# A change to a kernel

A Trainium2 kernel in raw Bass. Each change is traced through the code before it is run; then its result is given, and at the end why.

## The inputs

From the reference program:

~~~python
kernel_name = 'mk_xattn_seq_d2_seqx_r4_96f1b7'
~~~

The reference program's inputs, by name, type and shape:

~~~text
x: float32 [8, 256, 256]
ctx_1024: float32 [8, 256, 256]
L0_xattn_mmha_wq: float32 [256, 256]
L0_xattn_mmha_wq_b: float32 [256]
L0_xattn_mmha_wk: float32 [256, 256]
L0_xattn_mmha_wk_b: float32 [256]
L0_xattn_mmha_wv: float32 [256, 256]
L0_xattn_mmha_wv_b: float32 [256]
L0_xattn_mmha_wo: float32 [256, 256]
L0_xattn_mmha_wo_b: float32 [256]
L0_xattn_mha_wq: float32 [256, 256]
L0_xattn_mha_wq_b: float32 [256]
L0_xattn_mha_wk: float32 [256, 256]
L0_xattn_mha_wk_b: float32 [256]
L0_xattn_mha_wv: float32 [256, 256]
L0_xattn_mha_wv_b: float32 [256]
L0_xattn_mha_wo: float32 [256, 256]
L0_xattn_mha_wo_b: float32 [256]
L0_xattn_ln1_g: float32 [256]
L0_xattn_ln1_b: float32 [256]
L0_xattn_ln2_g: float32 [256]
L0_xattn_ln2_b: float32 [256]
L0_xattn_ln3_g: float32 [256]
L0_xattn_ln3_b: float32 [256]
L0_xattn_ffn_w1: float32 [256, 1024]
L0_xattn_ffn_b1: float32 [1024]
L0_xattn_ffn_w2: float32 [1024, 256]
L0_xattn_ffn_b2: float32 [256]
L1_xattn_sa_wq: float32 [256, 256]
L1_xattn_sa_bq: float32 [256]
L1_xattn_sa_wk: float32 [256, 256]
L1_xattn_sa_bk: float32 [256]
L1_xattn_sa_wv: float32 [256, 256]
L1_xattn_sa_bv: float32 [256]
L1_xattn_sa_wo: float32 [256, 256]
L1_xattn_sa_bo: float32 [256]
L1_xattn_ca_wq: float32 [256, 256]
L1_xattn_ca_bq: float32 [256]
L1_xattn_ca_wk: float32 [256, 256]
L1_xattn_ca_bk: float32 [256]
L1_xattn_ca_wv: float32 [256, 256]
L1_xattn_ca_bv: float32 [256]
L1_xattn_ca_wo: float32 [256, 256]
L1_xattn_ca_bo: float32 [256]
L1_xattn_ln1_g: float32 [256]
L1_xattn_ln1_b: float32 [256]
L1_xattn_ln2_g: float32 [256]
L1_xattn_ln2_b: float32 [256]
L1_xattn_ln3_g: float32 [256]
L1_xattn_ln3_b: float32 [256]
L1_xattn_router_w: float32 [256, 8]
L1_xattn_router_b: float32 [8]
L1_xattn_e_w1: float32 [8, 256, 1024]
L1_xattn_e_b1: float32 [8, 1024]
L1_xattn_e_w2: float32 [8, 1024, 256]
L1_xattn_e_b2: float32 [8, 256]
~~~

## The kernel

This version passes the check below. Parts that the changes do not touch are left out, as marked.

~~~python
from contextlib import ExitStack
import numpy as np
import concourse.bass as bass
from concourse import mybir
F32 = mybir.dt.float32
F32R = mybir.dt.float32r
BF16 = mybir.dt.bfloat16
U32 = mybir.dt.uint32
I32 = mybir.dt.int32
ALU = mybir.AluOpType
ACT = mybir.ActivationFunctionType
AX_X = mybir.AxisListType.X
P = 128
B, S, D = 8, 256, 256
H, DK = 16, 16
FF, E = 1024, 8
TILES = S // P
KC = D // P
FC = FF // P
HPC = H // KC
LANES = 4
TURNS = B // LANES
CALLS = 4
NCALL = CALLS * LANES
ALL_TILES = B * TILES
# ... lines 26 to 28 left out
GROUP = 256
GT = GROUP // P
TOP = 2
REGION = 2 * B * S
EXPERT_TILES = REGION // GROUP
SLOT_TILES = (TOP * B * S + E * (GROUP - 1)) // GROUP
assert SLOT_TILES % 2 == 1
PAIRS = SLOT_TILES // 2
PLACES = SLOT_TILES + 2
X_TILES = E * EXPERT_TILES + 1
WRITTEN_AT_FIRST = 16
FFN, FINAL = "ffn", "final"
LAG = {"scalar": {"ctx": 1, "T": 0.5, "q": 1, "k": 1, "v": 1, "out_T": 0.5, "up": 0.7, "head": 0.3, "shift": 0.5, "final_T": 0.5},
       "vector": {"max": 0.5, "q": 1.7, "k": 1.7, "wo": 1.2, "down": 2, "turn": 0.5, "out": 0.6, "ln": 1.3, "apply": 3, "router": 0.5},
       "gpsimd": {"T": 1, "ln": 1.4},
       "sync": {"ctx": 2, "q": 2, "k": 2, "shift": 1, "store": 1}}
MAX_PACE = 0.75
CAUSAL = (True, False, True, False)
def plan_slot(s):
    steps = []
    if 0 <= s - 3 < NCALL:
        c, lane = divmod(s - 3, LANES)
        steps += [(0.9, "weigh", lane, (c, 3)), (1.3, "out", lane, (c, 1)), (2.5, "turn", lane, c), (3.5, "out_T", lane, c), (5, "wo", lane, c)]
        if c == 1:
            steps += [(5.5, "ln", lane, FFN), (5.5, "apply", lane, FFN), (9.2, "T", lane, FFN)]
            steps += [(10.2 + j, "up", lane, j) for j in range(FC // 2)]
# ... lines 55 to 61 stand in the diff
            steps += [(1, "ctx", lane, 0)]
        if s == 0:
            steps += [(0, "ln", lane, c), (0, "apply", lane, c)]
        steps += [(1.5, "T", lane, c), (4, "q", lane, c), (6.5, "k", lane, c), (9, "v", lane, c)]
    if s + 1 < NCALL and (s + 1) // LANES != 2:
        c, lane = divmod(s + 1, LANES)
        steps += [(5.5, "ln", lane, c), (5.5, "apply", lane, c)]
    if 0 <= s - 1 < NCALL:
        c, lane = divmod(s - 1, LANES)
        steps += [(MAX_PACE * h, "max", lane, (c, h)) for h in range(H)]
        steps += [(MAX_PACE * H + 1.4, "shift", lane, c)]
    if 0 <= s - 2 < NCALL:
        c, lane = divmod(s - 2, LANES)
        steps += [(h + 0.1, "head", lane, (c, h)) for h in range(H)]
        steps += [(4 * g + 5.6, "weigh", lane, (c, g)) for g in range(3)]
        steps += [(10.7, "out", lane, (c, 0))]
# ... lines 78 to 81 left out
    for _, kind, lane, arg in STEPS:
# ... lines 83 to 86 left out
WORK_BANKS = 2
FREE_AT_FIRST = 1
USES = {"ctx": 1, "T": 1, "q": 1, "k": 1, "v": 1, "shift": 1, "turn": 2, "out_T": 1, "wo": 1, "up": 1, "down": 1, "final_T": 1, "router": 1, "rank": 1}
def count_work():
    uses, n = {}, 0
    for _, kind, lane, arg in STEPS:
# ... lines 93 to 96 left out
WORK, WORK_TOTAL, WORK_PER_BANK = count_work()
def build(nc, t, out):
    with ExitStack() as ctx:
        def sb(name, shape, dt=F32):
            return ctx.enter_context(nc.sbuf_tensor(name, shape, dt))
        x_rows = nc.dram_tensor("x_rows", [B, S, D], F32).ap()
        slots_x = nc.dram_tensor("slots_x", [X_TILES * GROUP, D], F32).ap()
        ident = sb("ident", [P, P])
        minus_half = sb("minus_half", [P, TILES])
        eps = sb("eps", [P, TILES])
        top = sb("top", [P, ALL_TILES, E])
        slot_of = sb("slot_of", [P, TOP, ALL_TILES], U32)
        next_slot = sb("next_slot", [P, E])
        attention_part(nc, t, x_rows, slots_x, ident, minus_half, eps, top, slot_of, next_slot)
        moe_part(nc, t, out, x_rows, slots_x, ident, minus_half, top, slot_of, next_slot)
def attention_part(nc, t, x_rows, slots_x, ident, minus_half, eps, top, slot_of, next_slot):
    with ExitStack() as ctx:
        def sb(name, shape, dt=F32):
            return ctx.enter_context(nc.sbuf_tensor(name, shape, dt))
        def ring(n, name, shape, dt=F32):
            return [sb(f"{name}{i}", shape, dt) for i in range(n)]
        def psum(name):
            return ctx.enter_context(nc.psum_tensor(name, [P, 512], F32))
        def sem(name):
            return ctx.enter_context(nc.semaphore(name))
        wq = [sb(f"wq{c}", [P, KC, D]) for c in range(CALLS)]
        wk = [sb(f"wk{c}", [P, KC, D]) for c in range(CALLS)]
        wv = [sb(f"wv{c}", [P, KC, D]) for c in range(CALLS)]
        wo = [sb(f"wo{c}", [P, KC, D]) for c in range(CALLS)]
        w1 = sb("w1", [P, KC, FF])
        w2 = sb("w2", [P, FC, D])
# ... lines 128 to 136 left out
        post = {3: "L1_xattn_ln1", FINAL: "L1_xattn_ln2"}
        gain = {k: sb(f"gain_{k}", [P, D]) for k in post}
        shift = {k: sb(f"shift_{k}", [P, D]) for k in post}
# ... lines 140 to 142 left out
        x = ring(LANES, "x", [P, TILES, D])
        cT = ring(LANES, "cT", [P, KC, S])
        q_stack = ring(3, "q_stack", [P, HPC, S], F32R)
        k_stack = ring(3, "k_stack", [P, HPC, S], F32R)
        v = ring(3, "v", [P, TILES, H, 2 * DK])
        ctx_in = ring(2, "ctx_in", [P, TILES, D])
        h = ring(2, "h", [P, TILES, D])
        hT = ring(2, "hT", [P, KC, S])
        u = ring(2, "u", [P, H // 4, S])
        q_hi, q_lo, k_hi, k_lo = (sb(n, [P, KC, S], F32R) for n in ("q_hi", "q_lo", "k_hi", "k_lo"))
        zeros = sb("zeros", [P, S])
        router_w = sb("router_w", [P, KC, E])
        router_b = sb("router_b", [P, E])
        iota_e = sb("router_iota", [P, E])
        before = sb("before", [P, P], BF16)
        ones = sb("ones", [P, P], BF16)
        logits = sb("logits", [P, TILES, E])
        ordered = sb("ordered", [P, TILES, E])
        index = sb("index", [P, TILES, E], U32)
        index_f = sb("index_f", [P, TILES, TOP])
        chosen = [sb(f"chosen{i}", [P, TILES, E]) for i in range(TOP)]
        both = sb("both", [P, TILES * E], BF16)
# ... lines 165 to 170 stand in the diff
        probs = ring(8, "probs", [P, TILES * S])
        inv_sum = sb("inv_sum", [P, TILES, H])
        o = sb("o", [P, TILES, D])
        oT = sb("oT", [P, KC, S])
        hidden = sb("hidden", [P, FC, S])
# ... lines 176 to 179 left out
        centred = sb("centred", [P, TILES, D])
        raw_q = [hidden[:, 2 * c:2 * c + 2, :] for c in range(CALLS)]
# ... lines 182 to 192 left out
        x_in = [sem(f"x_in{i}") for i in range(LANES)]
        ctx_loaded = [sem(f"ctx_loaded{i}") for i in range(2)]
        work_full = sem("work_full")
        work_free = [sem(f"work_free{i}") for i in range(WORK_BANKS)]
# ... lines 197 to 210 left out
        s1_free = [sem(f"s1_free{i}") for i in range(2)]
        s2_full = sem("s2_full")
        probs_ready = sem("probs_ready")
        weighed = [sem(f"weighed{i}") for i in range(2)]
        u_ready = [sem(f"u_ready{i}") for i in range(2)]
# ... lines 216 to 219 left out
        hidden_ready = sem("hidden_ready")
        final_T_ready = sem("final_T_ready")
        both_ready = sem("both_ready")
# ... lines 223 to 228 stand in the diff
            return it * TOTAL[kind] + PLACE[kind, lane, arg] + 1
        def filled(it, kind, lane, arg, j=0):
            return it * WORK_TOTAL + WORK[kind, lane, arg, j][0] + 1
        def bank(kind, lane, arg, j=0):
            return work[WORK[kind, lane, arg, j][1]]
        def freed(kind, lane, arg, j=0):
            return work_free[WORK[kind, lane, arg, j][1]]
        def bank_uses(it, kind, lane, arg, j=0):
            _, b, k = WORK[kind, lane, arg, j]
            return it * WORK_PER_BANK[b] + k + FREE_AT_FIRST
        def call(it, n):
            return it * NCALL + n
        def run(it, step, lag):
            own = [(at + lag.get(kind, 0), kind, lane, arg) for at, kind, lane, arg in STEPS if kind in step]
            for _, kind, lane, arg in sorted(own, key=lambda one: one[0]):
                step[kind](it, lane, arg)
        def exps_done(it, n, hd):
            return call(it, n) * H + hd + 1 + len(s2)
# ... lines 247 to 252 stand in the diff
        FIRST_ROWS = CALL_ROWS + 2
        REST_ROWS = (CALLS - 1) * CALL_ROWS + 2 + 2 * (len(pre) - 1) + 2 * len(post) + 2
        block = ctx.enter_context(nc.Block())
        @block.sync
        def _(sp):
            def rows_of(src, it, lane):
                return src.rearrange("b (t p) d -> p (b t) d", p=P)[:, bass.ds((it * LANES + lane) * TILES, TILES), :]
            def load_x(it, lane):
                sp.dma_start(x[lane][:], rows_of(t["x"], it, lane)).then_inc(x_in[lane], 16)
            def load_context(it, lane):
                sp.dma_start(ctx_in[lane % 2][:], rows_of(t["ctx_1024"], it, lane)).then_inc(ctx_loaded[lane % 2], 16)
            load_x(0, 0)
            load_context(0, 0)
            for c in range(CALLS):
                for w, key in ((raw_q, "q"), (raw_k, "k"), (wv, "v"), (wo, "o")):
                    sp.dma_start(w[c][:], t[layers[c].format(key)].rearrange("(k p) n -> p k n", p=P)).then_inc(loaded[c], 16)
# ... lines 269 to 276 stand in the diff
            sp.dma_start(slots_x[E * REGION:E * REGION + GROUP, :].rearrange("(g p) d -> p g d", p=P), zeros[:].unsqueeze(1).to_broadcast([P, GT, D])).then_inc(zeroed, 16)
            def stack_q(it, lane, c):
                buf = (c * LANES + lane) % 3
                sp.wait_ge(q_hi_ready, nth(it, "q", lane, c))
                for half in range(KC):
                    for row in (0, 2 * DK):
                        at = half * 64 + row
                        sp.dma_start(q_stack[buf][at:at + DK].bitcast(F32), q_hi[:, half, :].bitcast(F32)).then_inc(stacked[buf], 16)
                rows = q_stack[buf][3 * DK:3 * DK + 65:64].bitcast(F32)
                sp.dma_start(rows, zeros[0:2].unsqueeze(1).to_broadcast([2, HPC, S])).then_inc(stacked[buf], 16)
                sp.wait_ge(q_lo_ready, nth(it, "q", lane, c))
                for half in range(KC):
                    at = half * 64 + DK
                    sp.dma_start(q_stack[buf][at:at + DK].bitcast(F32), q_lo[:, half, :].bitcast(F32)).then_inc(stacked[buf], 16)
            def stack_k(it, lane, c):
                buf = (c * LANES + lane) % 3
                sp.wait_ge(k_hi_ready, nth(it, "k", lane, c))
                for half in range(KC):
                    for row in (0, DK):
                        at = half * 64 + row
                        sp.dma_start(k_stack[buf][at:at + DK].bitcast(F32), k_hi[:, half, :].bitcast(F32)).then_inc(stacked[buf], 16)
                sp.wait_ge(k_lo_ready, nth(it, "k", lane, c))
                for half in range(KC):
                    at = half * 64 + 2 * DK
                    sp.dma_start(k_stack[buf][at:at + DK].bitcast(F32), k_lo[:, half, :].bitcast(F32)).then_inc(stacked[buf], 16)
            def stack_shift(it, lane, c):
                sp.wait_ge(shift_T_ready, nth(it, "shift", lane, c))
                buf = (c * LANES + lane) % 3
                rows = q_stack[buf][3 * DK:3 * DK + 65:64].bitcast(F32)
                sp.dma_start(rows, neg_max_T[:].bitcast(F32)).then_inc(shift_stacked[buf], 16)
            def next_context(it, lane, _):
                sp.wait_ge(ctx_T_ready, nth(it, "ctx", lane, 0))
                if lane < 2:
                    load_context(it, lane + 2)
                else:
                    load_context((it + 1) % TURNS, lane - 2)
# ... lines 313 to 327 stand in the diff
        def _(pool):
            pool.memset(ident[:], 0.0)
            pool.memset(minus_half[:], -0.5)
            pool.memset(eps[:], EPS)
# ... lines 332 to 334 left out
            pool.memset(zeros[:], 0.0)
            pool.memset(ones[:], 1.0)
            pool.iota(iota_e[:], pattern=[[1, E]], base=0, channel_multiplier=0, allow_small_or_imprecise_dtypes=True)
            pool.iota(next_slot[:], pattern=[[REGION, E]], base=0, channel_multiplier=0, allow_small_or_imprecise_dtypes=True)
# ... lines 339 to 342 left out
            pool.drain()
# ... lines 344 to 348 left out
            pool.drain()
            pool.sem_inc(consts, 1)
            def inverse_root(it, lane, stage):
                pool.wait_ge(var_ready, nth(it, "ln", lane, stage))
                pool.tensor_tensor(var_eps[:], mean_var[:, :, 1], eps[:], ALU.add)
                pool.drain()
                pool.tensor_tensor(rstd[:], var_eps[:], minus_half[:], ALU.pow).then_inc(rstd_ready, 1)
            pool.wait_ge(loaded_rows, 16 * FIRST_ROWS)
            def add_bias(it, lane, stage):
                if stage == 1 and lane == 0:
                    pool.wait_ge(loaded_rest, 16 * REST_ROWS)
                pool.wait_ge(work_full, filled(it, "T", lane, stage))
                row = b2[:] if stage == FFN else bo[:, stage, :]
                pool.tensor_tensor(x[lane][:], x[lane][:], row.unsqueeze(1).to_broadcast([P, TILES, D]), ALU.add).then_inc(x_biased, 1)
            def scatter(it, lane, stage):
                pool.wait_ge(slots_ready, nth(it, "rank", lane, stage))
                pool.sem_inc(gate, 1)
# ... lines 366 to 376 stand in the diff
            def take(it, kind, lane, arg, j=0):
                pe.wait_ge(freed(kind, lane, arg, j), bank_uses(it, kind, lane, arg, j))
                return bank(kind, lane, arg, j)
            def transpose_rows(dst, src):
                for k in range(KC):
                    for i in range(TILES):
                        last = pe.transpose(dst[:, k * S + i * P:k * S + (i + 1) * P], src[:, i, k * P:(k + 1) * P], ident[:])
                return last
            def ctx_T(it, lane, _):
                pe.wait_ge(ctx_loaded[lane % 2], 16 * (it * 2 + lane // 2 + 1))
                transpose_rows(take(it, "ctx", lane, 0), ctx_in[lane % 2]).then_inc(work_full, 1)
            def rows_T(it, lane, stage):
# ... lines 389 to 391 left out
                else:
                    pe.wait_ge(h_ready, nth(it, "ln", lane, stage))
                    src = x[lane] if stage == 3 else h[lane % 2]
                transpose_rows(take(it, "T", lane, stage), src).then_inc(work_full, 1)
# ... lines 396 to 401 left out
            def project_q(it, lane, c):
                pe.wait_ge(reordered, c + 1)
                pe.wait_ge(hT_ready, nth(it, "T", lane, c))
                project(it, "q", lane, c, wq, hT[lane % 2])
            def project_k(it, lane, c):
                if not CAUSAL[c]:
                    pe.wait_ge(ctx_T_ready, nth(it, "ctx", lane, 0))
# ... lines 409 to 417 left out
            def scores_for_max(it, lane, arg):
# ... lines 419 to 422 left out
                pe.wait_ge(s1_free[hd % 2], call(it, n) * (H // 2) + hd // 2 + FREE_AT_FIRST)
# ... lines 424 to 432 left out
            def shift_T(it, lane, c):
                n = c * LANES + lane
                for i in range(2):
                    pe.wait_ge(s1_free[i], (call(it, n) + 1) * (H // 2) + FREE_AT_FIRST)
# ... lines 437 to 455 left out
            def weigh_values(it, lane, arg):
                c, g = arg
                n = c * LANES + lane
                dst, at = pv[g // 2], (g % 2) * S
                if g == 0:
                    pe.wait_ge(v_ready, nth(it, "v", lane, c))
                if g % 2 == 0:
                    pe.wait_ge(u_ready[g // 2], call(it, n) + FREE_AT_FIRST)
# ... lines 464 to 470 left out
                last.then_inc(weighed[g % 2], 1)
            def turn(it, lane, c):
                n = c * LANES + lane
                for i in range(2):
                    pe.wait_ge(u_ready[i], call(it, n) + 1 + FREE_AT_FIRST)
# ... lines 476 to 480 left out
            def out_T(it, lane, c):
                pe.wait_ge(o_ready, nth(it, "turn", lane, c))
                transpose_rows(take(it, "out_T", lane, c), o).then_inc(work_full, 1)
            def out_project(it, lane, c):
                pe.wait_ge(oT_ready, nth(it, "out_T", lane, c))
                project_rows(it, "wo", lane, c, wo[c], oT, KC)
            def final_T(it, lane, stage):
                pe.wait_ge(h_ready, nth(it, "ln", lane, stage))
                transpose_rows(take(it, "final_T", lane, stage), x[lane]).then_inc(work_full, 1)
            def router(it, lane, stage):
                pe.wait_ge(final_T_ready, nth(it, "final_T", lane, stage))
# ... lines 492 to 496 left out
            def rank(it, lane, stage):
                pe.wait_ge(both_ready, nth(it, "router", lane, stage))
# ... lines 499 to 501 left out
            def up(it, lane, j):
                if j == 0:
                    pe.wait_ge(loaded_ffn, 16 * 2)
                    pe.wait_ge(hT_ready, nth(it, "T", lane, FFN))
# ... lines 506 to 511 left out
            def down(it, lane, _):
                pe.wait_ge(hidden_ready, nth(it, "up", lane, FC // 2 - 1))
# ... lines 514 to 519 left out
        def _(act):
# ... lines 521 to 538 left out
            for k, name in post.items():
                act.dma_start(gain[k][:], t[name + "_g"].partition_broadcast(P)).then_inc(loaded_rest, 16)
                act.dma_start(shift[k][:], t[name + "_b"].partition_broadcast(P)).then_inc(loaded_rest, 16)
# ... lines 542 to 547 left out
            def ctx_T(it, lane, _):
                act.wait_ge(work_full, filled(it, "ctx", lane, 0))
                act.activation(cT[lane][:].rearrange("p k s -> p (k s)"), bank("ctx", lane, 0)[:], ACT.Copy).then_inc(freed("ctx", lane, 0), 1)
                act.drain()
                act.sem_inc(ctx_T_ready, 1)
            def rows_T(it, lane, stage):
                if stage == 1 and lane == 0:
                    act.wait_ge(loaded_rest, 16 * REST_ROWS)
                act.wait_ge(work_full, filled(it, "T", lane, stage))
                for k in range(KC):
                    dst, src = hT[lane % 2][:, k, :], bank("T", lane, stage)[:, k * S:(k + 1) * S]
                    if stage in pre:
                        last = act.activation(dst, src, ACT.Identity, bias=pre_shift[stage][:, k:k + 1], scale=pre_gain[stage][:, k:k + 1])
                    else:
                        last = act.activation(dst, src, ACT.Copy)
                last.then_inc(freed("T", lane, stage), 1)
                act.drain()
                act.sem_inc(hT_ready, 1)
            def final_T(it, lane, stage):
                act.wait_ge(work_full, filled(it, "final_T", lane, stage))
# ... lines 568 to 573 stand in the diff
                    for half in range(KC):
                        last = act.activation(dst[:, half, :], bank(kind, lane, c)[:, half * S:(half + 1) * S], ACT.Identity, bias=bias[:, c, half:half + 1])
                    last.then_inc(ready, 1)
                return step
            def shift_T(it, lane, c):
                act.wait_ge(work_full, filled(it, "shift", lane, c))
                act.activation(neg_max_T[:], bank("shift", lane, c)[0:H, 0:S], ACT.Copy).then_inc(shift_T_ready, 1)
                act.drain()
                act.sem_inc(freed("shift", lane, c), 1)
            def values(it, lane, c):
                act.wait_ge(work_full, filled(it, "v", lane, c))
                act.activation(v[(c * LANES + lane) % 3][:, :, :, 0:DK], bank("v", lane, c)[:].rearrange("p (t h d) -> p t h d", t=TILES, d=DK), ACT.Copy).then_inc(freed("v", lane, c), 1)
                act.drain()
                act.sem_inc(v_ready, 1)
            def out_T(it, lane, c):
                act.wait_ge(work_full, filled(it, "out_T", lane, c))
# ... lines 590 to 592 left out
                act.drain()
                act.sem_inc(freed("out_T", lane, c), 1)
            def up(it, lane, j):
                act.wait_ge(work_full, filled(it, "up", lane, j))
                for m in range(2):
                    f = 2 * j + m
                    act.activation(hidden[:, f, :], bank("up", lane, j)[:, m * S:(m + 1) * S], ACT.Relu, bias=b1[:, f:f + 1])
                act.drain()
                act.sem_inc(freed("up", lane, j), 1)
                act.sem_inc(hidden_ready, 1)
            def exps(it, lane, arg):
                c, hd = arg
                n = c * LANES + lane
                width = S + P if CAUSAL[c] else TILES * S
                act.wait_ge(s2_full, call(it, n) * H + hd + 1)
                if hd % 4 == 0:
                    act.wait_ge(weighed[hd // 4 % 2], call(it, n) * 2 + hd // 8 + FREE_AT_FIRST)
# ... lines 610 to 616 stand in the diff
                dve.memset(k_stack[i][:].bitcast(F32), 1.0)
                dve.memset(q_stack[i][:].bitcast(F32), 0.0)
            dve.drain()
# ... lines 620 to 627 left out
            dve.drain()
            dve.wait_ge(loaded_rows, 16 * FIRST_ROWS)
            dve.wait_ge(consts, 1)
            def norm(it, lane, stage):
                if stage == 0:
                    dve.wait_ge(x_in[lane], 16 * (it + 1))
# ... lines 634 to 636 left out
                dve.drain()
                for i in range(TILES):
                    dve.bn_aggr(mean_var[:, i, :], stats[:, i, :])
                dve.drain()
                dve.sem_inc(var_ready, 1)
            def apply_norm(it, lane, stage):
                src = x[lane]
                if stage in post:
                    for i in range(TILES):
                        dve.scalar_tensor_tensor(out=centred[:, i, :], in0=src[:, i, :], scalar=mean_var[:, i, 0:1], in1=gain[stage][:], op0=ALU.subtract, op1=ALU.mult)
                    dve.drain()
                dve.wait_ge(rstd_ready, nth(it, "ln", lane, stage))
# ... lines 649 to 654 left out
                dve.drain()
            def lo_part(kind, hi, dst, bias, hi_ready, ready):
                def step(it, lane, c):
# ... lines 658 to 663 left out
                    dve.drain()
                    dve.sem_inc(ready, 1)
                    dve.sem_inc(freed(kind, lane, c), 1)
                return step
            def row_max(it, lane, arg):
# ... lines 669 to 677 left out
                last.then_inc(s1_free[hd % 2], 1)
            def copy_out(it, lane, arg):
                c, i = arg
                n = c * LANES + lane
                dve.wait_ge(weighed[1], call(it, n) * 2 + i + 1 + FREE_AT_FIRST)
                dve.tensor_copy(u[n % 2][:, 2 * i:2 * i + 2, :].rearrange("p g s -> p (g s)"), pv[i][:]).then_inc(u_ready[i], 1)
            def normalise(it, lane, c):
                for qt in range(TILES):
# ... lines 686 to 688 left out
                    dve.drain()
                    dve.tensor_tensor(o[:, qt, :].rearrange("p (h d) -> p h d", d=DK), src[:, :, 0:DK],
                                      inv_sum[:, qt, :].unsqueeze(2).to_broadcast([P, H, DK]), ALU.mult).then_inc(freed("turn", lane, c, qt), 1)
                dve.drain()
                dve.sem_inc(o_ready, 1)
            def residual(it, kind, lane, arg, stage):
                dve.wait_ge(work_full, filled(it, kind, lane, arg))
                dve.wait_ge(x_biased, nth(it, "T", lane, stage))
                dve.tensor_tensor(x[lane][:], x[lane][:], bank(kind, lane, arg)[:].rearrange("p (t d) -> p t d", t=TILES), ALU.add).then_inc(x_ready, 1)
                dve.drain()
                dve.sem_inc(freed(kind, lane, arg), 1)
            def choose(it, lane, stage):
                dve.wait_ge(work_full, filled(it, "router", lane, stage))
                src = bank("router", lane, stage)[:, 0:TILES * E].rearrange("p (t e) -> p t e", e=E)
                dve.tensor_tensor(logits[:], src, router_b[:].unsqueeze(1).to_broadcast([P, TILES, E]), ALU.add).then_inc(freed("router", lane, stage), 1)
                dve.drain()
                for i in range(TILES):
                    dve.max(ordered[:, i, :], logits[:, i, :])
                dve.drain()
# ... lines 708 to 710 left out
                dve.drain()
                dve.tensor_copy(index_f[:], index[:, :, 0:TOP])
                dve.drain()
                wide = [P, TILES, E]
                for i in range(TOP):
                    dve.tensor_tensor(chosen[i][:], iota_e[:].unsqueeze(1).to_broadcast(wide), index_f[:, :, i:i + 1].to_broadcast(wide), ALU.is_equal)
                dve.drain()
                dve.tensor_tensor(both[:].rearrange("p (t e) -> p t e", e=E), chosen[0][:], chosen[1][:], ALU.add).then_inc(both_ready, 1)
            def give_slots(it, lane, stage):
                dve.wait_ge(work_full, filled(it, "rank", lane, stage))
                src = bank("rank", lane, stage)[:, 0:2 * TILES * E].rearrange("p (w t e) -> p w t e", w=2, e=E)
                for i in range(TILES):
                    dve.tensor_tensor(slot_e[:, i, :], src[:, 0, i, :], next_slot[:], ALU.add)
                    dve.drain()
                    dve.tensor_tensor(next_slot[:], src[:, 1, i, :], next_slot[:], ALU.add)
                    dve.drain()
                dve.sem_inc(freed("rank", lane, stage), 1)
                for i in range(TOP):
                    dve.tensor_tensor(slot_chosen[i][:], chosen[i][:], slot_e[:], ALU.mult)
                dve.drain()
                for i in range(TOP):
# ... lines 732 to 737 stand in the diff
                              "max": row_max, "out": copy_out, "turn": normalise,
                              "wo": lambda it, lane, c: residual(it, "wo", lane, c, c),
                              "down": lambda it, lane, _: residual(it, "down", lane, FFN, FFN),
                          "router": choose, "rank": give_slots}, LAG["vector"])
def count_residuals():
    place, n = {}, 0
    for _, kind, lane, arg in STEPS:
        if kind in ("wo", "down"):
            place[kind, lane, arg] = n
            n += 1
    return place
X_PLACE = count_residuals()
def moe_part(nc, t, out, x_rows, slots_x, ident, minus_half, top, slot_of, next_slot):
    with ExitStack() as ctx:
        def sb(name, shape, dt=F32):
            return ctx.enter_context(nc.sbuf_tensor(name, shape, dt))
        def two(name, shape, dt=F32):
            return [sb(f"{name}{i}", shape, dt) for i in range(2)]
        def sem(name):
            return ctx.enter_context(nc.semaphore(name))
        x_all = sb("x_all", [P, ALL_TILES, D])
        b1 = sb("e_b1", [P, E, FC])
        gain = sb("ln3_gain", [P, D])
        shift = sb("ln3_shift", [P, D])
# ... lines 762 to 769 stand in the diff
        past = sb("past", [P, PLACES, E])
        tiles_past = sb("tiles_past", [P, PLACES, E])
        passed = sb("passed", [P, PLACES])
        start = sb("start", [P, PLACES])
        source_f = sb("source_f", [P, PLACES])
        tile_expert = sb("tile_expert", [P, PLACES], I32)
        tile_source = sb("tile_source", [P, PLACES], I32)
        picks = TOP * ALL_TILES
# ... lines 778 to 780 left out
        share = sb("share", [P, ALL_TILES, TOP])
# ... lines 782 to 795 left out
        hidden = sb("e_hidden", [P, FC, GROUP])
        hidden_hi, hidden_lo = two("e_hidden_hi", [P, FC, GROUP], F32R), two("e_hidden_lo", [P, FC, GROUP], F32R)
        result = two("result", [P, GT, D])
        GOT = 4
        got = [sb(f"got{i}", [P, TOP, TILES, D]) for i in range(GOT)]
# ... lines 801 to 804 left out
        centred = sb("centred_e", [P, TILES, D])
        y = two("e_y", [P, TILES, D])
        bank = [ctx.enter_context(nc.psum_tensor(f"moe{i}", [P, 512], F32)) for i in range(8)]
        up_bank, down_bank, turn_bank = bank[0:4], bank[4:6], bank[6:8]
        slots_y = nc.dram_tensor("slots_y", [SLOT_TILES * GROUP, D], F32).ap()
        x_tiles = slots_x.rearrange("(s g p) d -> p (s g) d", p=P, g=GT)
        y_tiles = slots_y.rearrange("(s g p) d -> p (s g) d", p=P, g=GT)
        gate = sem("gate")
# ... lines 813 to 820 stand in the diff
        w1_loaded, w2_loaded = sem("w1_loaded"), sem("w2_loaded")
        b2_loaded = [sem(f"b2_loaded{i}") for i in range(2)]
        rows_loaded = [sem(f"rows_loaded{i}") for i in range(2)]
# ... lines 824 to 831 left out
        hidden_ready = sem("e_hidden_ready")
        hidden_hi_ready = sem("hidden_hi_ready")
# ... lines 834 to 838 left out
        gathered = [sem(f"gathered{b}") for b in range(B)]
# ... lines 840 to 844 left out
        QUARTERS = FC // 2
# ... lines 846 to 848 left out
        def _(sp):
# ... lines 850 to 855 left out
            def source(s):
                return sp.value_load(tile_source[0:1, bass.ds(s, 1)], min_val=0, max_val=E * EXPERT_TILES)
            def fetch_first(e):
                sp.dma_start(w1[:], w1_rows[:, bass.ds(e * KC, KC), :]).then_inc(w1_loaded, 16)
            def fetch_second(e):
                sp.dma_start(w2[:], w2_rows[:, bass.ds(e * FC, FC), :]).then_inc(w2_loaded, 16)
            def fetch_bias(e, i):
                sp.dma_start(b2_e[i][:].unsqueeze(1), t["L1_xattn_e_b2"][bass.ds(e, 1), :].partition_broadcast(P)).then_inc(b2_loaded[i], 16)
            def fetch_rows(at, i):
                sp.dma_start(rows[i][:], x_tiles[:, bass.ds(at * GT, GT), :]).then_inc(rows_loaded[i], 16)
            def write(s, i):
                sp.wait_ge(result_ready, s + 1)
                sp.dma_start(y_tiles[:, bass.ds(s * GT, GT), :], result[i][:]).then_inc(written[i], 16)
            sp.wait_ge(tiles_known, 1)
            e0, e1 = expert(0), expert(1)
            fetch_first(e0)
# ... lines 872 to 878 stand in the diff
            fetch_first(e1)
            sp.wait_ge(w2_lo_ready, QUARTERS)
            fetch_second(e1)
            fetch_bias(e1, 1)
            sp.dma_start(x_all[:], x_rows.rearrange("b (t p) d -> p (b t) d", p=P)).then_inc(x_loaded, 16)
            sp.dma_start(gain[:], t["L1_xattn_ln3_g"].partition_broadcast(P)).then_inc(small, 16)
            sp.dma_start(shift[:], t["L1_xattn_ln3_b"].partition_broadcast(P)).then_inc(small, 16)
            def step(n, i, e, at):
                sp.wait_ge(rows_T_full, n + 1)
                fetch_rows(at, i)
                sp.wait_ge(w1_lo_ready, (n + 2) * QUARTERS)
# ... lines 890 to 892 left out
            sp.wait_ge(w2_lo_ready, 2 * QUARTERS)
            fetch_second(e2)
            with sp.Fori(0, PAIRS) as j:
                for i in (1, 0):
                    n = j * 2 + 2 - i
                    e, next_e, at = expert(n + 2), expert(n + 1), source(n + 2)
# ... lines 899 to 901 left out
                    sp.wait_ge(w2_lo_ready, (n + 2) * QUARTERS)
# ... lines 903 to 911 left out
            for b in range(B):
                sp.wait_ge(y_ready, b + 1)
                sp.dma_start(out_rows[:, b * TILES:(b + 1) * TILES, :], y[b % 2][:]).then_inc(y_out[b % 2], 16)
            for i in range(2):
# ... lines 916 to 943 stand in the diff
                pool.wait_ge(written[i], 16 * (PAIRS + 1 - i) + WRITTEN_AT_FIRST)
            pool.wait_ge(results_known, 1)
            def inverse_root(b):
                pool.wait_ge(var_ready, b + 1)
                pool.tensor_tensor(rstd[:], var_eps[:], minus_half[:], ALU.pow).then_inc(rstd_ready, 1)
            for b in range(B):
                if b >= GOT:
                    pool.wait_ge(summed, b - GOT + 1)
                for m in range(TILES):
                    for j in range(TOP):
                        at = j * ALL_TILES + b * TILES + m
                        pool.indirect_dma_start(got[b % GOT][:, j, m, :], None, slots_y, bass.IndirectOffsetOnAxis(ap=result_slot[:, at:at + 1], axis=0)).then_inc(gathered[b], 16)
                if b >= 1:
                    inverse_root(b - 1)
            inverse_root(B - 1)
        @block.tensor
        def _(pe):
# ... lines 961 to 970 left out
            def up(n, i):
                pe.wait_ge(rows_lo_ready, n + 1)
                for q in range(QUARTERS):
                    pe.wait_ge(w1_lo_ready, n * QUARTERS + q + 1)
                    if not isinstance(n, int):
                        pe.wait_ge(hidden_ready, (n - 1) * QUARTERS + q + 1)
# ... lines 977 to 982 left out
            def down(n, i):
                for m in range(GT):
                    for f in range(FC):
                        if m == 0 and f % 2 == 0:
                            pe.wait_ge(w2_lo_ready, n * QUARTERS + f // 2 + 1)
                            pe.wait_ge(hidden_lo_ready, n * QUARTERS + f // 2 + 1)
# ... lines 989 to 1001 left out
        def _(act):
            def first_high(s, i, q):
# ... lines 1004 to 1006 left out
                act.activation(w1_hi[i][:, :, cols], w1[:, :, cols], ACT.Copy).then_inc(w1_hi_ready, 1)
            def step(n, i):
                act.wait_ge(rows_T_full, n + 1)
                act.activation(rows_hi[i][:].rearrange("p k g -> p (k g)"), turn_bank[i][:], ACT.Copy).then_inc(rows_hi_ready, 1)
                act.wait_ge(b1_ready, n + 1)
                for q in range(QUARTERS):
                    first_high(n + 1, 1 - i, q)
                    if not isinstance(n, int):
                        act.wait_ge(hidden_lo_ready, (n - 1) * QUARTERS + q + 1)
                    act.wait_ge(up_full, n * QUARTERS + q + 1)
                    for m in range(2):
# ... lines 1018 to 1028 stand in the diff
                first_high(0, 0, q)
            act.wait_ge(gaps, 2)
            act.activation(ratio[:], ratio[:], ACT.Exp).then_inc(exps, 1)
            step(0, 0)
            with act.Fori(0, PAIRS) as j:
                for i in (1, 0):
                    step(j * 2 + 2 - i, i)
        @block.vector
        def _(dve):
# ... lines 1038 to 1045 stand in the diff
            then(dve.tensor_scalar(tiles_i[:], counts[:], float(GROUP - 1), None, ALU.add))
            then(dve.tensor_scalar(tiles_i[:], tiles_i[:], GROUP.bit_length() - 1, None, ALU.logical_shift_right))
            dve.tensor_copy(tiles_f[:], tiles_i[:])
            then(dve.tensor_copy(ends[0][:], tiles_i[:]))
            at = 0
            for step in (1, 2, 4):
                dve.tensor_copy(ends[1 - at][:, 0:step], ends[at][:, 0:step])
                then(dve.tensor_tensor(ends[1 - at][:, step:], ends[at][:, step:], ends[at][:, :-step], ALU.add))
                at = 1 - at
            end = ends[at]
            then(dve.tensor_tensor(past[:], end[:].unsqueeze(1).to_broadcast([P, PLACES, E]), iota_s[:].unsqueeze(2).to_broadcast([P, PLACES, E]), ALU.is_le))
            dve.tensor_tensor(tiles_past[:], past[:], tiles_f[:].unsqueeze(1).to_broadcast([P, PLACES, E]), ALU.mult)
            then(dve.tensor_reduce(passed[:], past[:], AX_X, ALU.add))
            dve.tensor_reduce(start[:], tiles_past[:], AX_X, ALU.add)
            dve.tensor_scalar(tile_expert[:], passed[:], float(E - 1), None, ALU.min)
            then(dve.scalar_tensor_tensor(out=source_f[:], in0=passed[:], scalar=float(EXPERT_TILES), in1=iota_s[:], op0=ALU.mult, op1=ALU.add))
            then(dve.tensor_tensor(source_f[:], source_f[:], start[:], ALU.subtract))
            then(dve.tensor_scalar(tile_source[:], source_f[:], float(E * EXPERT_TILES), None, ALU.min))
            dve.sem_inc(tiles_known, 1)
            def fetch_bias(s, i):
                e = dve.value_load(tile_expert[0:1, bass.ds(s, 1)], min_val=0, max_val=E - 1)
                dve.tensor_copy(b1_e[i][:].unsqueeze(1), b1[:, bass.ds(e, 1), :]).then_inc(b1_ready, 1)
            def first_low(s, i, q):
                dve.wait_ge(w1_hi_ready, s * QUARTERS + q + 1)
                cols = slice(q * 2 * P, (q + 1) * 2 * P)
                dve.tensor_tensor(w1_lo[i][:, :, cols], w1[:, :, cols], w1_hi[i][:, :, cols].bitcast(F32), ALU.subtract).then_inc(w1_lo_ready, 1)
            def second_low(s, i, q):
                dve.wait_ge(w2_hi_ready, s * QUARTERS + q + 1)
# ... lines 1074 to 1077 left out
            def hidden_low(n, i, q):
                dve.wait_ge(hidden_hi_ready, n * QUARTERS + q + 1)
                dve.tensor_tensor(hidden_lo[i][:, 2 * q:2 * q + 2, :], hidden[:, 2 * q:2 * q + 2, :], hidden_hi[i][:, 2 * q:2 * q + 2, :].bitcast(F32), ALU.subtract).then_inc(hidden_lo_ready, 1)
            def add_bias(n, i, nth):
# ... lines 1082 to 1084 left out
                dve.tensor_tensor(result[i][:], down_bank[i][:].rearrange("p (g d) -> p g d", g=GT), b2_e[i][:].unsqueeze(1).to_broadcast([P, GT, D]), ALU.add).then_inc(result_ready, 1)
            def shares():
                dve.wait_ge(exps, 1)
# ... lines 1088 to 1091 left out
                dve.wait_ge(exps, 2)
# ... lines 1093 to 1095 left out
            def result_places():
# ... lines 1097 to 1106 left out
                dve.sem_inc(results_known, 1)
# ... lines 1108 to 1113 left out
            for i in range(2):
                dve.sem_inc(written[i], WRITTEN_AT_FIRST)
# ... lines 1116 to 1136 left out
            for b in range(B):
                rows_b = range(b * TILES, (b + 1) * TILES)
                dve.wait_ge(gathered[b], 16 * TOP * TILES)
# ... lines 1140 to 1176 left out
~~~

## The check

Each version is built for the chip and then run in the instruction-level simulator with its race detector on. The run must end, and the outputs must be finite and agree with the reference within bounds. A version can fail by a data race, a semaphore race, a deadlock, NaN or inf, wrong values, a read of memory that it has not written, or a refusal by the build. The simulator fills memory that was never written with NaN and refuses most reads of bytes that still belong to an earlier tile.

## Change 1, to the kernel above

~~~diff
--- before.py
+++ after.py
@@ -55,7 +55,14 @@
             steps += [(14.4, "down", lane, FFN)]
         elif c == CALLS - 1:
             steps += [(5.5, "ln", lane, FINAL), (5.5, "apply", lane, FINAL), (12, "store", lane, FINAL), (12, "final_T", lane, FINAL),
-                      (14.4, "router", lane, FINAL), (19, "rank", lane, FINAL), (21, "scatter", lane, FINAL), (25, "reload", lane, FINAL)]
+                      (14.4, "router", lane, FINAL), (19, "rank", lane, FINAL), (21, "scatter", lane, FINAL)]
+            if lane == LANES - 1:
+                steps += [(19.8, "tails", lane, FINAL)]
+    if s in (0, 1):
+        steps += [(8, "load", s + 2, "late")]
+    if s == NCALL + 2:
+        steps += [(25, "free", lane, "late") for lane in (2, 3)]
+        steps += [(0, "load", lane, "early") for lane in (0, 1)]
     if s < NCALL:
         c, lane = divmod(s, LANES)
         if c == 0:
@@ -165,6 +172,7 @@
         slot_e = sb("slot_e", [P, TILES, E])
         slot_chosen = [sb(f"slot_chosen{i}", [P, TILES, E]) for i in range(TOP)]
         slot_f = sb("slot_f", [P, TOP, TILES])
+        free_slot = sb("free_slot", [P, E], I32)
         slots = [sb(f"slots{i}", [P, TOP, TILES], U32) for i in range(LANES)]
         neg_max = sb("neg_max", [P, TILES, H])
         neg_max_T = sb("neg_max_T", [H, S], F32R)
@@ -223,6 +231,10 @@
         slots_ready = sem("slots_ready")
         scattered = [sem(f"scattered{i}") for i in range(LANES)]
         zeroed = sem("zeroed")
+        x_free = [sem(f"x_free{i}") for i in range(2)]
+        counted = sem("counted")
+        tails_zeroed = sem("tails_zeroed")
+        tails_gate = sem("tails_gate")
         gate = sem("scatter_gate")
         stored = sem("stored")
         def nth(it, kind, lane, arg):
@@ -247,6 +259,7 @@
         def buffer_uses(it, n):
             return it * len(range(n % 3, NCALL, 3)) + n // 3 + 1
         STACK_LOADS = 13
+        SCATTER = 16 * TOP * TILES
         layers = ["L0_xattn_mmha_w{}", "L0_xattn_mha_w{}", "L1_xattn_sa_w{}", "L1_xattn_ca_w{}"]
         biases = ["L0_xattn_mmha_w{}_b", "L0_xattn_mha_w{}_b", "L1_xattn_sa_b{}", "L1_xattn_ca_b{}"]
         CALL_ROWS = 2 * KC + 2
@@ -269,8 +282,6 @@
                 if c == 0:
                     load_x(0, 1)
                     load_context(0, 1)
-                    for lane in range(2, LANES):
-                        load_x(0, lane)
             for w, name in ((w1, "L0_xattn_ffn_w1"), (w2, "L0_xattn_ffn_w2")):
                 sp.dma_start(w[:], t[name].rearrange("(k p) n -> p k n", p=P)).then_inc(loaded_ffn, 16)
             sp.wait_ge(consts, 1)
@@ -313,15 +324,21 @@
             def store(it, lane, _):
                 sp.wait_ge(work_full, filled(it, "final_T", lane, FINAL))
                 sp.dma_start(rows_of(x_rows, it, lane), x[lane][:]).then_inc(stored, 16)
-            def reload(it, lane, _):
-                sp.wait_ge(scattered[lane], 16 * TOP * TILES * (it + 1))
-                load_x((it + 1) % TURNS, lane)
+            def load(it, lane, when):
+                if when == "late":
+                    sp.wait_ge(x_free[lane - 2], it + FREE_AT_FIRST)
+                    load_x(it, lane)
+                else:
+                    sp.wait_ge(scattered[lane], SCATTER * (it + 1))
+                    load_x((it + 1) % TURNS, lane)
             with sp.Fori(0, TURNS) as it:
-                run(it, {"ctx": next_context, "q": stack_q, "k": stack_k, "shift": stack_shift, "store": store, "reload": reload}, LAG["sync"])
+                run(it, {"ctx": next_context, "q": stack_q, "k": stack_k, "shift": stack_shift, "store": store, "load": load}, LAG["sync"])
             sp.wait_ge(zeroed, 16)
-            sp.wait_ge(stored, 16 * B)
+            for lane in (0, 1):
+                sp.wait_ge(x_in[lane], 16 * (TURNS + 1))
             for lane in range(LANES):
-                sp.wait_ge(x_in[lane], 16 * (TURNS + 1))
+                sp.wait_ge(scattered[lane], SCATTER * TURNS)
+            sp.wait_ge(tails_zeroed, 16 * E * TURNS)
             for i in range(2):
                 sp.wait_ge(ctx_loaded[i], 16 * (2 * TURNS + 1))
         @block.gpsimd
@@ -366,11 +383,14 @@
                 for i in range(TILES):
                     for j in range(TOP):
                         pool.indirect_dma_start(slots_x, bass.IndirectOffsetOnAxis(ap=slots[lane][:, j, i:i + 1], axis=0), x[lane][:, i, :], None).then_inc(scattered[lane], 16)
+            def free_x(it, lane, _):
+                pool.wait_ge(scattered[lane], SCATTER * (it + 1))
+                pool.sem_inc(x_free[lane - 2], 1)
             with pool.Fori(0, TURNS) as it:
-                run(it, {"ln": inverse_root, "T": add_bias, "scatter": scatter}, LAG["gpsimd"])
+                run(it, {"ln": inverse_root, "T": add_bias, "scatter": scatter, "free": free_x}, LAG["gpsimd"])
         @block.tensor
         def _(pe):
-            for free in (*work_free, *s1_free, *u_ready, *weighed):
+            for free in (*x_free, *work_free, *s1_free, *u_ready, *weighed):
                 pe.sem_inc(free, FREE_AT_FIRST)
             pe.sem_inc(probs_ready, len(s2))
             pe.wait_ge(consts, 1)
@@ -568,6 +588,12 @@
                 act.activation(hT[lane % 2][:].rearrange("p k s -> p (k s)"), bank("final_T", lane, stage)[:], ACT.Copy).then_inc(final_T_ready, 1)
                 act.drain()
                 act.sem_inc(freed("final_T", lane, stage), 1)
+            def tails(it, lane, _):
+                act.wait_ge(counted, it + 1)
+                act.sem_inc(tails_gate, 1)
+                for e in range(E):
+                    at = act.value_load(free_slot[0:1, e:e + 1], min_val=0, max_val=E * REGION - GROUP)
+                    act.dma_start(slots_x[bass.ds(at, GROUP), :].rearrange("(g p) d -> p g d", p=P), zeros[:].unsqueeze(1).to_broadcast([P, GT, D])).then_inc(tails_zeroed, 16)
             def hi_part(kind, dst, bias, ready):
                 def step(it, lane, c):
                     act.wait_ge(work_full, filled(it, kind, lane, c))
@@ -610,7 +636,7 @@
                 act.activation(probs[hd % 8][:, 0:width], s2[hd % 2][:, 0:width], ACT.Exp, scale=SCALE).then_inc(probs_ready, 1)
             with act.Fori(0, TURNS) as it:
                 run(it, {"ctx": ctx_T, "v": values, "T": rows_T, "q": hi_part("q", q_hi, bq, q_hi_ready), "k": hi_part("k", k_hi, bk, k_hi_ready),
-                              "shift": shift_T, "head": exps, "out_T": out_T, "up": up, "final_T": final_T}, LAG["scalar"])
+                              "shift": shift_T, "head": exps, "out_T": out_T, "up": up, "final_T": final_T, "tails": tails}, LAG["scalar"])
         @block.vector
         def _(dve):
             for i in range(2):
@@ -732,6 +758,8 @@
                     dve.tensor_reduce(slot_f[:, i, :], slot_chosen[i][:], AX_X, ALU.add)
                 dve.drain()
                 dve.tensor_copy(slots[lane][:], slot_f[:]).then_inc(slots_ready, 1)
+                if lane == LANES - 1:
+                    dve.tensor_copy(free_slot[:], next_slot[:]).then_inc(counted, 1)
                 dve.tensor_copy(slot_of[:, :, bass.ds((it * LANES + lane) * TILES, TILES)], slot_f[:])
             with dve.Fori(0, TURNS) as it:
                 run(it, {"ln": norm, "apply": apply_norm, "q": lo_part("q", q_hi, q_lo, bq, q_hi_ready, q_lo_ready), "k": lo_part("k", k_hi, k_lo, bk, k_hi_ready, k_lo_ready),
@@ -762,8 +790,6 @@
         iota_e = sb("iota_e", [P, E])
         iota_s = sb("iota_s", [P, PLACES])
         counts = sb("counts", [P, E])
-        free_slot = sb("free_slot", [P, E], I32)
-        zeros = sb("e_zeros", [P, D])
         tiles_i = sb("tiles_i", [P, E], I32)
         tiles_f = sb("tiles_f", [P, E])
         ends = [sb(f"ends{i}", [P, E]) for i in range(2)]
@@ -813,8 +839,6 @@
         small = sem("small_loaded")
         x_loaded = sem("x_loaded")
         made = sem("made")
-        counted = sem("counted")
-        tails_zeroed = sem("tails_zeroed")
         gaps, exps = sem("gaps"), sem("exps")
         tiles_known = sem("tiles_known")
         results_known = sem("results_known")
@@ -872,7 +896,6 @@
             fetch_second(e0)
             fetch_bias(e0, 0)
             at0, at1 = source(0), source(1)
-            sp.wait_ge(tails_zeroed, 16 * E)
             fetch_rows(at0, 0)
             fetch_rows(at1, 1)
             sp.wait_ge(w1_lo_ready, QUARTERS)
@@ -916,28 +939,20 @@
                 sp.wait_ge(y_out[i], 16 * (B // 2))
         @block.gpsimd
         def _(pool):
-            pool.memset(zeros[:], 0.0)
             pool.iota(iota_e[:], pattern=[[1, E]], base=0, channel_multiplier=0, allow_small_or_imprecise_dtypes=True)
             pool.iota(iota_s[:], pattern=[[1, PLACES]], base=0, channel_multiplier=0, allow_small_or_imprecise_dtypes=True)
             pool.drain()
             pool.sem_inc(made, 1)
-            def hidden_high(n, i):
-                for q in range(QUARTERS):
-                    pool.wait_ge(hidden_ready, n * QUARTERS + q + 1)
-                    pool.sem_inc(gate, 1)
-                    pool.tensor_copy(hidden_hi[i][:, 2 * q:2 * q + 2, :], hidden[:, 2 * q:2 * q + 2, :]).then_inc(hidden_hi_ready, 1)
             def second_high(s, i):
                 pool.wait_ge(w2_loaded, 16 * (s + 1))
                 pool.sem_inc(gate, 1)
                 for q in range(QUARTERS):
                     pool.tensor_copy(w2_hi[i][:, 2 * q:2 * q + 2, :], w2[:, 2 * q:2 * q + 2, :]).then_inc(w2_hi_ready, 1)
             second_high(0, 0)
-            hidden_high(0, 0)
             second_high(1, 1)
             with pool.Fori(0, PAIRS) as j:
                 for i in (1, 0):
                     n = j * 2 + 2 - i
-                    hidden_high(n, i)
                     pool.wait_ge(down_full, n)
                     second_high(n + 1, 1 - i)
             for i in range(2):
@@ -1018,11 +1033,8 @@
                         f = 2 * q + m
                         last = act.activation(hidden[:, f, :], up_bank[q][:, m * GROUP:(m + 1) * GROUP], ACT.Gelu, bias=b1_e[i][:, f:f + 1])
                     last.then_inc(hidden_ready, 1)
-            act.wait_ge(made, 1)
-            act.wait_ge(counted, 1)
-            for e in range(E):
-                at = act.value_load(free_slot[0:1, e:e + 1], min_val=0, max_val=E * REGION - GROUP)
-                act.dma_start(slots_x[bass.ds(at, GROUP), :].rearrange("(g p) d -> p g d", p=P), zeros[:].unsqueeze(1).to_broadcast([P, GT, D])).then_inc(tails_zeroed, 16)
+                    act.drain()
+                    act.activation(hidden_hi[i][:, 2 * q:2 * q + 2, :], hidden[:, 2 * q:2 * q + 2, :], ACT.Copy).then_inc(hidden_hi_ready, 1)
             act.wait_ge(gaps, 1)
             act.activation(gap[:].rearrange("p t e -> p (t e)"), gap[:].rearrange("p t e -> p (t e)"), ACT.Exp).then_inc(exps, 1)
             for q in range(QUARTERS):
@@ -1038,8 +1050,6 @@
             def then(_):
                 dve.drain()
             wide = [P, ALL_TILES, E]
-            then(dve.tensor_copy(free_slot[:], next_slot[:]))
-            dve.sem_inc(counted, 1)
             dve.tensor_tensor(gap[:], top[:], top[:, :, 0:1].to_broadcast(wide), ALU.subtract).then_inc(gaps, 1)
             dve.wait_ge(made, 1)
             then(dve.scalar_tensor_tensor(out=counts[:], in0=iota_e[:], scalar=-float(REGION), in1=next_slot[:], op0=ALU.mult, op1=ALU.add))
~~~

### Trace

1. Hunks in order.
- Plan: "reload" goes; "tails" (lane 3, 19.8), "load" late (slots 0 and 1, lanes 2 and 3), "load" early and "free" (slot 18) arrive.
- Attention SBUF: `free_slot` [P, 8] I32.
- Semaphores: `x_free[0..1]`, `counted`, `tails_zeroed`, `tails_gate`.
- `SCATTER` = 16·2·2 = 64.
- SP start: first loads of lanes 2 and 3 leave.
- SP loop and tail: `load` replaces `reload`; the wait on `stored` goes, and waits on `scattered` and `tails_zeroed` come in.
- Pool: `free_x`. PE: one starting increment for `x_free`.
- ACT: `tails`, eight zeroing DMAs into `slots_x` per turn.
- DVE: `free_slot` copy after lane 3.
- MoE: old tails, `e_zeros`, `counted` and the `tails_zeroed` wait go; `hidden_high` moves from Pool to ACT.

2. Constants: B = 8, LANES = 4, so TURNS = 2. NCALL = 16. Lane L of call 3 finishes in slot L + 15, so lane 3 finishes in slot 18 = NCALL + 2.

3. Do the late loads deadlock? In turn 0, `sp.wait_ge(x_free[lane - 2], it + FREE_AT_FIRST)` needs 1, which PE supplies. In turn 1 it needs 2, supplied by `pool.sem_inc(x_free[lane - 2], 1)` at the end of turn 0, after `scattered[lane]` reaches 64. Pool's scatter precedes that in its own order and needs nothing that SP issues in turn 1. Lane 2's norm sits at slot 1, 5.5, and its load at slot 0, 8. No cycle appears.

4. Early loads: lane 0 waits `scattered[0]` ≥ 64 in turn 0 and 128 in turn 1. Lane 0 scatters from slot 15 and lane 1 from slot 16; neither needs lane 3's later store. x_in[0] ends at 16·3 = 48, matching `16 * (TURNS + 1)`; lanes 2 and 3 end at 32, which the norm waits cover. Counts agree.

5. `free_slot` before its first read: DVE writes it from `next_slot` after draining the adds, and `.then_inc(counted, 1)` precedes ACT's `act.wait_ge(counted, it + 1)`. In turn 1 DVE overwrites it only after many waits on later ACT work such as `final_T_ready` through PE. The value read was finished by then. The address is bounded: at most 2048 rows of a 4096-row region are used, so a 256-row tail stays in its region. `zeros` is [P, 256], equal to D, and in SBUF. Legal.

6. What do the tail DMAs overwrite? At the end of turn 0 they cover rows [free_slot[e], free_slot[e] + 256) of each expert. Turn 0's own scatters lie below free_slot, so those are disjoint. In turn 1, `slot_e` is formed by adding `next_slot`, so the first rows scattered to expert e begin at exactly turn 0's free_slot[e]. The same DRAM rows are written by an ACT DMA and by a Pool indirect DMA.

7. Is there an order between them? The DMA increments `tails_zeroed`. Its only printed wait is `sp.wait_ge(tails_zeroed, 16 * E * TURNS)`, after SP's loop. Pool's scatter has `pool.wait_ge(slots_ready, ...)`, `pool.sem_inc(gate, 1)`, then the indirect DMAs. `tails_gate` is incremented by ACT before the DMAs are issued, so it cannot report their completion. ACT's later progress shows issue only. The Trainium skill's DMA page says nothing orders DMAs across the engines and that the author's ordering is the completion semaphore. So the write-after-write is open in turn 1. In time they are nearly a turn apart, so values would probably come out right, but nothing orders them.

8. Example: if turn 0 gave expert 0 130 rows, the tail is rows 130 to 385; lane 0 in turn 1 scatters its first expert-0 token to row 130. A collision needs only one token on that expert in turn 1, which 1024 tokens with two choices each make near certain for some expert.

9. The removed `sp.wait_ge(stored, 16 * B)`: who then orders x_rows? `store` issues eight DMAs into `x_rows`; MoE reads it with `sp.dma_start(x_all[:], x_rows...)`. `stored` now has no printed waiter. Waits on `x_in[0]`, `x_in[1]` and `scattered` count other DMAs. Lane 3's last store is issued in slot 18 at 13, after the early loads at slot 18, 0, so even those loads come earlier on the queue. Both store and read are SP DMAs, but the same DMA page states that a later DMA on one queue can read stale bytes that an earlier one is still writing. This is a second unordered pair: write then read of DRAM. Whether a block's end drains DMAs is not in the printed lines; the kept explicit waits on other DMAs suggest it is not relied on.

10. Could queue order be credited? The passing reload overwrote `x[lane]` after the store read it, with no printed wait on `stored`. That is a read before a write, which one queue does cover when the later descriptor follows on the same engine. Even if queue order were granted to step 9, step 7 has ACT and Pool as issuers, hence different queues.

11. `hidden_hi` on ACT: `act.drain()` separates the Gelu writes from the Copy that reads `hidden`. `hidden_hi[i]` was last read by down(n − 2). `act.wait_ge(up_full, n * QUARTERS + q + 1)` comes after PE issued up(n), later than down(n − 2), and matmuls complete in order. The next step's write of `hidden` waits `hidden_lo_ready`, which follows `hidden_hi_ready`. ACT output in SBUF as F32R is as `w1_hi` already has. This place is sound.

12. Pool's MoE loop without `hidden_high`: `second_high(n + 1, 1 - i)` still waits `down_full` ≥ n, so down(n − 1), the last reader of that buffer, is finished. `second_high(1, 1)` waits `w2_loaded` ≥ 32, and SP supplies that after `w2_lo_ready`. Closed.

13. MoE rows without the `tails_zeroed` wait: SP waits for 16·8·2 = 256 before its attention block ends, covering `fetch_rows`. Closed.

14. Weighing: the ACT tail zeroing of turn 0 against the Pool scatter of turn 1 is unordered on every schedule and is met first, inside the loop; the `x_rows` store against the `x_all` load follows. Deadlock and build refusal look unlikely. The forecast is a data race in DRAM; doubt remains over how finely the detector follows indirect DMA addresses and queue order.

Verdict before the run: it fails with a data race (chance of passing: 22 in 100).

### Result

The version failed with a data race.

~~~text
RaceCondition: Single-core race (core 0)
WRITE(slots_x) without proper synchronization with prior op WRITE(slots_x) that updates tails_zeroed to 128, but this WRITE only waited on tails_zeroed >= 0. Both are SDMA packets (numbered per (queue, engine) ring, over the whole run, in the order their producers registered them): prior is packets on HWDGE queue of Activation (qActDynamicHW) engines 0,1,2,3,4,5,6,7,8,9,10,11,12,13,14,15 (#45 on engine 0); current is packet #16 on SWDGE queue 0 (qPoolDynamic) engine 0: different DMA queues, and nothing but a waited semaphore orders packets across queues. Remedy: wait the earlier DMA's semaphor [cut]
Prior Instruction I-8092 : ACT DMACopy out=[dt.float32@slots_x_set:R[Activation_tmp_8090][[256, 128], [32768, 2], [1, 256]], R64[Activation_bcreg1_lo:Activation_bcreg1_hi]] in=[dt.float32@zeros_set:[[256, 128], [0, 2], [1, 256]], R64[Activation_bcreg1_lo:Activation_bcreg1_hi]] queue=qActDynamicHW mode=Copy oob_is_err=True cce_op=AluOpType.bypass single_packet=False ant_dge_precooked=True  update:S[tails_zeroed]+=16
Current Instruction I-755 :  PL DMACopy out=[dt.float32@slots_x_set:[[256, 33024], [1, 256]]] in=[dt.float32@x0_set:[[512, 128], [1, 256]], dt.uint32@slots0_set:[[4, 128], [1, 1]], R[Pool_last_index_753]] queue=qPoolDynamic mode=Copy oob_is_err=True cce_op=AluOpType.bypass single_packet=False ant_dge_precooked=False  update:S[scattered0]+=16
~~~

## Trying a fix

Step 7: I-8092, ACT's tail DMA, takes `tails_zeroed` to 128; Pool's I-755 scatter has waited only for 0. The remedy text is cut. Pool must await each previous turn's eight tails before lane 0. Step 9's missing `stored` wait is the same slip, also mended.

~~~diff
--- before.py
+++ after.py
@@ -340,4 +340,5 @@
                 sp.wait_ge(scattered[lane], SCATTER * TURNS)
             sp.wait_ge(tails_zeroed, 16 * E * TURNS)
+            sp.wait_ge(stored, 16 * B)
             for i in range(2):
                 sp.wait_ge(ctx_loaded[i], 16 * (2 * TURNS + 1))
@@ -380,4 +381,6 @@
             def scatter(it, lane, stage):
                 pool.wait_ge(slots_ready, nth(it, "rank", lane, stage))
+                if lane == 0:
+                    pool.wait_ge(tails_zeroed, 16 * E * it)
                 pool.sem_inc(gate, 1)
                 for i in range(TILES):
~~~

Lane 0 waits for 0, then 128, so every turn 1 scatter follows turn 0's tails. Later tails follow through Pool's `rstd_ready` for lane 3 and DVE's `counted`, if lane 0's scatter precedes that norm, as the plan suggests. No cycle appears: turn 0's tails need nothing from turn 1. `stored` reaches 128 before the MoE read. The remaining risk is a fault in the MoE part, which the failing run may not have reached; a pass is likely. Chance of passing: 83 in 100.

The patched version passed the check.

The pass confirms that the wait on `tails_zeroed` before lane 0's scatters clears the reported race; no chip ran it. That wait cures the fault and keeps turn 0's zeroing under turn 1's earlier work. The restored `stored` wait adds more order than the chip needs. "Step 9's missing `stored` wait is the same slip" is false: `w2_loaded` and then `w2_lo_ready` already order those stores before the `x_all` load.

## Why change 1 failed

For these two writes, ACT's zeroing first and Pool's scatter after it on another DMA queue, only a waited completion semaphore gives the order, as the message and the Trainium skill's DMA page say. Before the change, the zeroing ran in the MoE part after all scatters, and `fetch_rows` waited for it. On a chip a late zero would erase a token's row, but the two writes lie nearly a turn apart; no run shows whether that would happen.

The trace in hindsight. The forecast of a data race was right, and steps 6 and 7 decided it.

Step 9 is false where it says "This is a second unordered pair", and step 14 repeats it as the fault that "follows". `fetch_second(e0)` follows the stores on SP. Pool waits for `w2_loaded`, DVE's `second_low` waits for Pool, and SP waits for `w2_lo_ready` before it loads `x_all`. The Trainium skill's DMA page says that a semaphore increment lands after every earlier write of its DMA engine, and that 128-partition shapes use all 16 engines. So the stores have landed by then even without a wait on `stored`. The definition of `w2_rows` and the increment of `w2_lo_ready` stand in left-out lines.

Step 11's order of `up(n)` after `down(n − 2)` rests on left-out PE lines.

The result answers step 14's doubt only in part. The detector does flag this indirect scatter, but the message prints its output as all 33024 rows of `slots_x`, so it does not show how finely the addresses are followed.

To carry over. When a DMA write that ran once after a loop is moved into it, check the next trip's reads and writes of the same bytes, and look for a wait on a completion semaphore that covers the moved DMA before they are issued, on the issuing engine or on one whose signal that engine waits for.
